# A change to a kernel

A Trainium2 kernel in raw Bass. Each change is traced through the code before it is run; then its result is given, and at the end why.

## The inputs

The reference program's inputs, by name, type and shape:

~~~text
x: float32 [32, 32, 256]
ctx_1024: float32 [32, 257, 256]
mask_1x1xSxS2_fk1: float32 [1, 1, 32, 257]
L0_xattn_Wq: float32 [256, 256]
L0_xattn_bq: float32 [256]
L0_xattn_Wk: float32 [256, 256]
L0_xattn_bk: float32 [256]
L0_xattn_Wv: float32 [256, 256]
L0_xattn_bv: float32 [256]
L0_xattn_Wo: float32 [256, 256]
L0_xattn_bo: float32 [256]
L0_attn_Wqkv: float32 [256, 768]
L0_attn_conv_w: float32 [256, 16, 4]
L0_attn_conv_b: float32 [256]
L0_attn_null_k: float32 [1, 1, 256]
L0_attn_null_v: float32 [1, 1, 256]
L0_attn_W_out: float32 [256, 256]
L0_attn_b_out: float32 [256]
L0_ffn_router_w: float32 [8, 256]
L0_ffn_w1: float32 [8, 1024, 256]
L0_ffn_b1: float32 [8, 1024]
L0_ffn_w2: float32 [8, 256, 1024]
L0_ffn_b2: float32 [8, 256]
L1_xattn_Wq: float32 [256, 256]
L1_xattn_Wk: float32 [256, 256]
L1_xattn_Wv: float32 [256, 256]
L1_xattn_Wo: float32 [256, 256]
L1_xattn_q_norm_w: float32 [16]
L1_xattn_k_norm_w: float32 [16]
L1_ffn_w_gate: float32 [256, 8]
L1_ffn_w1: float32 [8, 256, 512]
L1_ffn_w3: float32 [8, 256, 512]
L1_ffn_w2: float32 [8, 512, 256]
~~~

## The kernel

This version passes the check below. Parts that the changes do not touch are left out, as marked.

~~~python
from contextlib import ExitStack
import concourse.bass as bass
import numpy as np
from concourse import mybir
F32 = mybir.dt.float32
U32 = mybir.dt.uint32
I32 = mybir.dt.int32
ALU = mybir.AluOpType
ACT = mybir.ActivationFunctionType
AX_X = mybir.AxisListType.X
P = 128
B, T, D = 32, 32, 256
S = 257
NH, HD = 16, 16
KC = D // P
NT = B * T // P
QB = P // T
QS = QB * S
LASTKEY = S - 1
KW2 = LASTKEY // P
# ... lines 21 to 26 left out
NTILE = (TOPK * TOK + E_ * (P - 1)) // P
# ... lines 28 to 32 left out
ROOT_STEPS = 12
# ... lines 34 to 46 left out
HG = 3
# ... lines 48 to 50 left out
def shape_constants():
# ... lines 52 to 69 left out
    def rope(pos, theta):
        freqs = np.float32(theta) ** (-np.arange(0, HD, 2, dtype=np.float32) / np.float32(HD))
        ang = pos.astype(np.float32)[:, None] * freqs[None]
        return np.concatenate([np.cos(ang), np.cos(ang), -np.sin(ang), np.sin(ang)], 1) * HD ** 0.5
# ... lines 74 to 100 left out
def perceiver_block(nc, io, out):
    ctx = ExitStack()
    with ctx:
        def sb(name, shape, dt=F32):
# ... lines 105 to 108 left out
        upper = ctx.enter_context(nc.psum_tensor("upper", [P, 4, 512], F32))
        bank = [lower[:, i, :] for i in range(4)] + [upper[:, i, :] for i in range(4)]
# ... lines 111 to 125 left out
        wo = [sb(f"wo{l}", [P, KC, D]) for l in range(2)]
# ... lines 127 to 132 left out
        ropew = sb("ropew", [P, 2 * HD * (2 + KW2)])
# ... lines 134 to 140 left out
            def take(self, *shape):
                n = int(np.prod(shape))
                v = arena[:, self.at:self.at + n]
                self.at += n
                assert self.at <= 26000, self.at
                if len(shape) == 1:
                    return v
                names = "abcd"[:len(shape)]
                return v.rearrange(f"p ({' '.join(names)}) -> p {' '.join(names)}",
                                   **{m: s for m, s in zip(names, shape)})
# ... lines 151 to 178 left out
        xs = [Signals(sem, f"cross{l}_") for l in range(2)]
        selfs = [Signals(sem, f"self{l}_") for l in range(2)]
        ms = Signals(sem, "experts_")
        OF = [len(range(k, NTILE, EB)) for k in range(EB)]
        ar = Arena()
        ctxb = [ar.take(KC, QS) for _ in range(2)]
# ... lines 185 to 213 stand in the diff
        rowmax = [xsmall[:, 24 + 4 * i:28 + 4 * i] for i in range(2)]
        root_v = sb("root_v", [P, NT * NH])
        root_t = sb("root_t", [P, NT * NH])
        root_y = sb("root_y", [P, NT * NH], I32)
# ... lines 218 to 228 stand in the diff
            k2 = (k + c) % 2
            pair = (n + c - k2) // 2 if isinstance(n, int) else it + (k + c - k2) // 2
            return n + c, k2, (j + by) % QB, pair
        def there(n):
            return not isinstance(n, int) or 0 <= n < NT
        def batch(n, j):
            return QB * n + j
# ... lines 236 to 240 left out
        ar = Arena()
# ... lines 242 to 256 left out
        ar = Arena()
# ... lines 258 to 263 left out
        ar = Arena()
        HC = (H0 // P, H1 // P)
        EW = (KC * H0 + H0 // P * D, 2 * KC * H1 + H1 // P * D)
# ... lines 267 to 304 left out
        def _(sp):
# ... lines 306 to 336 left out
            def expert_traffic(l):
                q = ms
                base = l * NTILE
# ... lines 340 to 384 left out
        def after(eng, sem, value):
            if not isinstance(value, int) or value > 0:
                eng.wait_ge(sem, value)
        def slots(eng, slot, first, last=None):
# ... lines 389 to 419 left out
        def _(pe):
            mm = nc.tensor.matmul
# ... lines 422 to 431 left out
            def cross(l, early=False):
# ... lines 433 to 440 left out
                def last_keys():
                    for c in range(KC):
                        ins = mm(bank[7][0:B, 0:D], ctxl[:, c, :], wkv[l][:, c, 0:D], start=(c == 0), stop=(c == KC - 1))
                    ins.then_inc(q["lastkeys"], 1)
                def turn_last_keys():
                    pe.wait_ge(q["lastkeys"], 5)
# ... lines 447 to 464 stand in the diff
                        if l == 0:
                            o, a, v = bank[6 + w][:, 0:S], wkv[l][:, c, w * P:w * P + P], ctxb[k2][:, c, j2 * S:j2 * S + S]
                        else:
                            o, a, v = bank[6 + w][:, 0:D], ctxb[k2][:, c, j2 * S + w * P:j2 * S + w * P + P], wkv[l][:, c, 0:D]
                        ins = mm(o, a, v, start=(c == 0), stop=(c == KC - 1))
                    ins.then_inc(q["kw"], 1)
                def turn_keys(n, k, j, it, w):
# ... lines 472 to 484 stand in the diff
                def values(n, k, j, it, w):
# ... lines 486 to 498 stand in the diff
                    ins.then_inc(q["vw"], 1)
                def scores(n, k, j, it):
                    n2, k2, j2, pair = ahead(n, k, j, it, 1)
                    if not there(n2):
                        return
                    b2 = batch(n2, j2)
                    if l == 0:
                        pe.wait_ge(q["kc"], KW2 * b2 + KW2)
# ... lines 507 to 529 left out
                    ins.then_inc(q["turnw"], 1)
                def weigh(n, k, j, it):
                    if not there(n):
                        return
                    b = batch(n, j)
# ... lines 535 to 542 stand in the diff
                            for i in range(4):
                                mm(bank[5][32 * i:32 * i + 32, 64 * c:64 * c + 64],
                                   vb[j % 2][:, w, c * P + 32 * i:c * P + 32 * i + 32], probT[j % 2][:, w, i, 64 * c:64 * c + 64],
                                   start=(w == 0), stop=(w == KW2 - 1))
# ... lines 547 to 575 stand in the diff
                        m, h = divmod(i, 2)
                        pe.wait_ge(ln_copied, 4 * 0 + 2 * h + 2)
                        after(pe, q["qc"], i - 1)
                        for c in range(KC):
                            ins = mm(bank[4 + i % 2][:, :], wq[0][:, c, m * P:m * P + P], xnT[:, c, h * 512:h * 512 + 512],
# ... lines 581 to 586 left out
                elif early:
# ... lines 588 to 591 left out
                    pe.wait_ge(q["lastkeys"], 2)
                    slots(pe, slot, -KEYS_AHEAD[l], 1 - EARLY)
                    return
                else:
# ... lines 596 to 613 left out
                    pe.wait_ge(q["lastkeys"], 7)
# ... lines 615 to 634 left out
            def self_short():
                q = selfs[0]
                def project(i):
                    m, h = ITEMS[i]
                    after(pe, q["prc"], i - 1)
                    for c in range(KC):
                        ins = mm(bank[4 + i % 2][:, :], wqkv[:, c, m * P:m * P + P], xnT[:, c, h * 512:h * 512 + 512],
                                 start=(c == 0), stop=(c == KC - 1))
                    ins.then_inc(q["prw"], 1)
# ... lines 644 to 648 left out
                def values(n):
                    after(pe, q["vbd"], n)
                    after(pe, q["normed"], n - 1)
                    for c in range(KC):
                        ins = nc.tensor.transpose(bank[0][0:KG, c * P:c * P + P], vcT[:, c, n, :, :].rearrange("p r k -> p (r k)"),
                                                  ident)
                    ins.then_inc(q["vrw"], 1)
# ... lines 656 to 662 left out
                def turns(n):
                    pe.wait_ge(q["exp"], n + 1)
                    after(pe, q["ptc"], n)
                    flat = sc[n % 2].rearrange("p h k -> p (h k)")
# ... lines 667 to 670 left out
                def weigh(n):
                    pe.wait_ge(q["ptc"], n + 1)
                    pe.wait_ge(q["vbd"], min(n + 2, NT))
                    for a in range(2 * HG):
                        at, end = HG * HD * a, min(HG * HD * (a + 1), D)
                        ins = mm(bank[0][:, D + at:D + end], scT[n % 2][0:KG, a, :], vbd[n % 2][0:KG, at:end],
                                 start=True, stop=True)
                    ins.then_inc(q["pvw"], 1)
                def turn_back(n):
                    pe.wait_ge(q["normed"], n + 1)
                    after(pe, q["avc"], n)
                    flat = av[n % 2].rearrange("p h d -> p (h d)")
# ... lines 683 to 732 left out
            def self_gram():
# ... lines 734 to 755 left out
                def weigh(n):
                    pe.wait_ge(q["keptv"], 2 * n + 2)
                    pe.wait_ge(q["keptg"], 2 * n + 2)
                    after(pe, q["outc"], n)
                    for r in range(GH):
                        for g in range(4):
                            ins = mm(bank[2][PAD * g:PAD * g + PAD, r * P:r * P + P], xpad[:, n, 4 * r + g, :],
                                     gram[g][n % 2][:, r, :], start=True, stop=True)
                    ins.then_inc(q["pvw"], 1)
# ... lines 765 to 782 left out
            def experts(l, s):
                q = ms
                base = l * NTILE
# ... lines 786 to 815 left out
                def hidden(m, k, it):
                    pe.wait_ge(q["xsc"], base + m + 1)
                    pe.wait_ge(q[f"w{k}"], (32 if l == 0 else 16) * (2 * l * OF[k] + it + 1))
                    for half in range(2):
# ... lines 820 to 823 left out
                        for i in range(4):
                            for c in range(KC):
                                at = c * H0 + (4 * half + i) * P if l == 0 else half * KC * H1 + c * H1 + i * P
# ... lines 827 to 829 left out
                def lower(m, k):
                    pe.wait_ge(q["upc"], 2 * base + (2 if l == 0 else 1) * (m + 1))
                    after(pe, q["dnc"], base + m - 1)
                    for i in range(nh):
                        at = EW[l] - nh * D + i * D
                        ins = mm(bank[4 + k % 2][:, 0:D], eh[k % 2][:, i, :], ew[k][:, at:at + D], start=(i == 0), stop=(i == nh - 1))
                    ins.then_inc(q["dnw"], 1)
                def ahead(by, m, k, it):
                    return m + by, (k + by) % EB, it + (k + by) // EB
# ... lines 839 to 862 left out
        def _(act):
            copy = ACT.Copy
            A = nc.scalar.activation
            def ln_root(s):
                act.wait_ge(ln_var, s + 1)
                A(ln_sd[:, :], ln_ve[:, :], ACT.Sqrt).then_inc(ln_std, 1)
            def ln_copy(s):
                for b in range(4):
                    act.wait_ge(ln_turned, 4 * TURNS[s] + b + 1)
                    A(xnT[:, :, 256 * b:256 * b + 256].rearrange("p c (t q) -> p t c q", t=2),
                      bank[b][:, :].rearrange("p (t c q) -> p t c q", t=2, c=KC), copy).then_inc(ln_copied, 1)
            def cross(l, early=False):
                q = xs[l]
                def last_values():
                    act.wait_ge(q["lvw"], 1)
                    for m in range(KC):
                        raw = bank[6][:, m * B:m * B + B]
                        if l == 0:
                            ins = A(vlast[l][:, m, :], raw, ACT.Identity, bias=vec[:, V_BV + m:V_BV + m + 1])
                        else:
                            ins = A(vlast[l][:, m, :], raw, copy)
# ... lines 884 to 893 stand in the diff
                def squares(n, k, j, it):
                    n2, k2, j2, pair = ahead(n, k, j, it, SUMS_AHEAD)
                    if l == 0 or not there(n2):
                        return
# ... lines 898 to 904 stand in the diff
                        return
                    b2 = batch(n2, j2)
                    act.wait_ge(q["tw"], KW2 * b2 + w + 1)
                    after(act, q["scores"], b2 - 1)
                    A(ktb[j2 % 2][:, :, w * P:w * P + P], bank[6 + w][:, 0:D].rearrange("p (c r) -> p c r", c=KC), copy)\
                        .then_inc(q["tc"], 1)
                def values(n, k, j, it, w):
                    n2, k2, j2, pair = ahead(n, k, j, it, 1)
                    if not there(n2):
                        return
                    b2 = batch(n2, j2)
                    act.wait_ge(q["vw"], KW2 * b2 + w + 1)
                    after(act, q["pvw"], b2 - 1)
                    A(vb[j2 % 2][:, w, :], bank[6 + w][:, 0:D], copy).then_inc(q["vc"], 1)
                def exps(n, k, j, it, half):
                    n2, k2, j2, pair = ahead(n, k, j, it, 1)
                    if not there(n2):
                        return
                    b2 = batch(n2, j2)
                    act.wait_ge(q["negmax"], 2 * b2 + half + 1)
                    if half == 0:
                        after(act, q["turnw"], KW2 * (b2 - 1))
                        after(act, q["share"], b2 - 1)
                    for i in (2 * half, 2 * half + 1):
                        src = prob[j2 % 2][:, i, :] if l == 0 else bank[i][:, 0:S]
                        A(prob[j2 % 2][:, i, :], src, ACT.Exp, bias=negmax[j2 % 2][:, i:i + 1],
                          accum_out=rowsum[j2 % 2][:, i:i + 1]).then_inc(q["probs"], 1)
                def turned(n, k, j, it):
                    if not there(n):
                        return
                    b = batch(n, j)
                    act.wait_ge(q["turnw"], KW2 * b + 1)
                    after(act, q["pvw"], b - 1)
                    A(probT[j % 2][:, 0, :, :].rearrange("p i q -> p (i q)"), bank[4][:, :], copy).then_inc(q["turnc"], 1)
                def shared(n, k, j, it):
                    if not there(n):
                        return
                    b = batch(n, j)
                    act.wait_ge(q["pvw"], b + 1)
# ... lines 944 to 959 stand in the diff
                        act.wait_ge(q["qw"], i + 1)
                        A(qT[:, m, h * 512:h * 512 + 512], bank[4 + i % 2][:, :], ACT.Identity,
                          bias=vec[:, V_BQ + m:V_BQ + m + 1]).then_inc(q["qc"], 1)
                    last_values()
                    slots(act, slot, -KEYS_AHEAD[l])
                elif early:
                    last_values()
                    act.wait_ge(q["lastkeys"], 2)
                    A(lsq[0:B, :], lraw[0:B, :], ACT.Square).then_inc(q["lastkeys"], 1)
                    slots(act, slot, -KEYS_AHEAD[l], 1 - EARLY)
                else:
                    qsq = outT.rearrange("p c n -> p (c n)").rearrange("p (t d) -> p t d", t=NT)
                    for t in range(NT):
                        act.wait_ge(q["qw"], t + 1)
                        A(qsq[:, t, :], bank[4 + t % 2][:, 0:D], ACT.Square)
                        A(xn[:, t, :], bank[4 + t % 2][:, 0:D], copy).then_inc(q["qc"], 1)
                    act.wait_ge(q["lastkeys"], 6)
                    A(klast[:, :, :], bank[5][:, 0:KC * B].rearrange("p (c b) -> p c b", c=KC), copy).then_inc(q["lastkeys"], 1)
                    slots(act, slot, 1 - EARLY, -1)
                    for b in range(4):
                        act.wait_ge(q["qtw"], b + 1)
                        A(qT[:, :, 256 * b:256 * b + 256].rearrange("p c (t q) -> p t c q", t=2),
                          bank[b][:, :].rearrange("p (t c q) -> p t c q", t=2, c=KC), copy).then_inc(q["qtc"], 1)
                    slots(act, slot, -1)
            def fold_output():
                q = selfs[0]
                act.wait_ge(q["wow"], 1)
                A(woT.rearrange("p c d -> p (c d)"), bank[4][:, :], copy).then_inc(q["wfc"], 1)
                for i in range(KC):
                    act.wait_ge(q["wfw"], i + 1)
                    A(wf[:, i, :], bank[5 + i][:, :], copy).then_inc(q["wfc"], 1)
            def self_short():
                q = selfs[0]
                def projected(i):
                    m, h = ITEMS[i]
                    act.wait_ge(q["prw"], i + 1)
                    A((qT, kT, vT)[m // 2][:, m % 2, h * 512:h * 512 + 512], bank[4 + i % 2][:, :], copy).then_inc(q["prc"], 1)
                def compressed(kind, c):
                    act.wait_ge(q["cvw"], KC * kind + c + 1)
# ... lines 999 to 1007 left out
                def exps(n):
                    act.wait_ge(q["sub"], n + 1)
                    v = sc[n % 2][:, 0:NH, :].rearrange("p h k -> p (h k)")
                    A(v, v, ACT.Exp).then_inc(q["exp"], 1)
                def turned(n):
                    act.wait_ge(q["ptw"], n + 1)
                    after(act, q["pvw"], n - 1)
                    A(scT[n % 2].rearrange("p a q -> p (a q)")[0:KG, :],
                      upper[:, 2:4, :].rearrange("p j c -> p (j c)")[0:KG, 0:2 * HG * P], copy).then_inc(q["ptc"], 1)
                def turned_back(n):
                    act.wait_ge(q["avw"], n + 1)
                    after(act, q["aw"], n - 1)
                    A(avT[n % 2].rearrange("p c q -> p (c q)"), bank[1][:, 0:D], copy).then_inc(q["avc"], 1)
# ... lines 1021 to 1042 left out
            def self_gram():
                q = selfs[1]
                def turned(t):
                    if t >= NT:
                        return
                    act.wait_ge(q["turnw"], t + 1)
                    A(xpadT[:, :, t * P:t * P + P], bank[t % 2][:, :].rearrange("p (r q) -> p r q", q=P), copy)\
                        .then_inc(q["turnc"], 1)
                def exps(n, g):
                    if n >= NT:
                        return
                    act.wait_ge(q["sw"], 2 * n + g // 2 + 1)
                    after(act, q["pvw"], n - 1)
                    A(gram[g][n % 2].rearrange("p r q -> p (r q)"), upper[:, g, :], ACT.Exp, scale=HD ** -0.5)\
                        .then_inc(q["exp"], 1)
# ... lines 1058 to 1071 left out
            def experts(l):
                q = ms
                base = l * NTILE
# ... lines 1075 to 1106 left out
        def _(dve):
# ... lines 1108 to 1113 left out
            def ln(s):
# ... lines 1115 to 1124 left out
                V.tensor_scalar(ln_ve[:, :], ln_mv[:, :, 1], 1e-5, None, ALU.add).then_inc(ln_var, 1)
                dve.wait_ge(ln_std, s + 1)
                mine(V.reciprocal(ln_rs[:, :], ln_sd[:, :]))
                for t in range(NT):
                    to, of = xn[:, t, :], x[:, t, :]
                    if s == 4:
                        to, of = xpad[:, t, :, 0:HD], of.rearrange("p (h d) -> p h d", d=HD)
                    V.tensor_scalar(to, of, ln_mv[:, t, 0:1], ln_rs[:, t:t + 1], ALU.subtract, ALU.mult).then_inc(ln_norm, 1)
            def finish(ins, q, t):
                ins.then_inc(x_ready if t == NT - 1 else q, 1)
            def cross(l, early=False):
                q = xs[l]
                def maxima(n, k, j, it):
                    n2, k2, j2, pair = ahead(n, k, j, it, 1)
# ... lines 1139 to 1146 left out
                    for half in range(2):
                        two = slice(2 * half, 2 * half + 2)
                        if l == 0:
# ... lines 1150 to 1154 left out
                            dve.wait_ge(q["masked"], 4 * b2 + 2 * half + 2)
                            V.tensor_scalar(negmax[p][:, two], rowmax[p][:, two], -1.0, None, ALU.mult).then_inc(q["negmax"], 1)
# ... lines 1157 to 1159 left out
                def shares(n, k, j, it):
                    if not there(n):
                        return
                    b, p = batch(n, j), j % 2
                    dve.wait_ge(q["probs"], 4 * b + 4)
                    V.reciprocal(rcp[p], rowsum[p]).then_inc(q["recip"], 1)
                    dve.wait_ge(q["recip"], b + 1)
                    after(dve, q["pvw"], b - 1)
                    V.tensor_tensor(share[p], const[:, C_SAME:C_SAME + 32].unsqueeze(1).to_broadcast([P, 4, 32]),
                                    rcp[p].unsqueeze(2).to_broadcast([P, 4, 32]), ALU.mult).then_inc(q["share"], 1)
                def turned(n, k, j, it):
                    if not there(n):
                        return
                    b = batch(n, j)
                    dve.wait_ge(q["turnw"], KW2 * b + 2)
                    after(dve, q["pvw"], b - 1)
                    V.tensor_copy(probT[j % 2][:, 1, :, :].rearrange("p i q -> p (i q)"), bank[4][:, :]).then_inc(q["turnc"], 1)
                def merge(n, k, j):
# ... lines 1178 to 1182 left out
                     .then_inc(q["merge"], 1)
                    dve.wait_ge(q["merge"], 2 * b + 1)
                    V.tensor_tensor(merged, pairs[:, :, 0, :], pairs[:, :, 1, :], ALU.add).then_inc(q["merge"], 1)
                    dve.wait_ge(q["merge"], 2 * b + 2)
                    V.tensor_tensor(attended[k][:, :, T * j:T * j + T], merged,
                                    vlast[l][:, :, bass.ds(b, 1)].to_broadcast([P, KC, T]), ALU.add).then_inc(q["outc"], 1)
# ... lines 1189 to 1195 stand in the diff
                    ins.then_inc(q["xa"], 1)
# ... lines 1197 to 1262 stand in the diff
                    for t in range(NT):
                        ins = V.tensor_tensor(x[:, t, :], x[:, t, :], bo_bc[:, :], ALU.add)
                    mine(ins)
                    slots(dve, slot, -KEYS_AHEAD[l])
                elif early:
                    dve.wait_ge(q["lastkeys"], 1)
                    V.tensor_copy(lraw[0:B, :], bank[7][0:B, 0:D]).then_inc(q["lastkeys"], 1)
                    dve.wait_ge(q["lastkeys"], 3)
                    mine(V.tensor_reduce(lss[0:B, :], lsq[0:B, :].rearrange("p (h d) -> p h d", d=HD), AX_X, ALU.add))
                    inv_root(lr[0:B, :], lss[0:B, :], NH, mine, B)
                    V.tensor_tensor(lsq[0:B, :].rearrange("p (h d) -> p h d", d=HD), lraw[0:B, :].rearrange("p (h d) -> p h d", d=HD),
                                    lr[0:B, :].unsqueeze(2).to_broadcast([B, NH, HD]), ALU.mult).then_inc(q["lastkeys"], 1)
                    slots(dve, slot, -KEYS_AHEAD[l], 1 - EARLY)
                    return
                else:
# ... lines 1278 to 1280 left out
                    h3 = lambda v: v.rearrange("p (a d) -> p a d", d=HD)
                    bc = lambda v, n: v.unsqueeze(1).to_broadcast([P, NT * NH, n])
# ... lines 1283 to 1290 left out
                    V.tensor_tensor(q0, q1, q2, ALU.add).then_inc(q["qrope"], 1)
# ... lines 1292 to 1294 left out
            def self_short():
                q = selfs[0]
                heads = lambda n: sc[n % 2][:, 0:NH, :]
                def values(n):
                    dve.wait_ge(q["vrw"], n + 1)
                    after(dve, q["pvw"], n - 1)
                    V.tensor_tensor(vbd[n % 2][0:KG, :], bank[0][0:KG, 0:D], const[0:KG, C_HEAD:C_HEAD + D], ALU.mult)\
                     .then_inc(q["vbd"], 1)
# ... lines 1303 to 1317 left out
                def norm(n):
                    dve.wait_ge(q["pvw"], n + 1)
                    after(dve, q["avw"], n - 1)
                    V.tensor_tensor(av[n % 2], bank[0][:, D:2 * D].rearrange("p (h d) -> p h d", d=HD),
                                    srcp[:, :].unsqueeze(2).to_broadcast([P, NH, HD]), ALU.mult).then_inc(q["normed"], 1)
# ... lines 1323 to 1333 left out
                for i in range(4):
                    kind, c = divmod(i, 2)
                    first = (kcT[:, c, :, 0:1] if kind == 0 else
# ... lines 1337 to 1352 left out
            def self_gram():
                q = selfs[1]
                def turned(t):
                    if t >= NT:
                        return
                    dve.wait_ge(q["turnw"], t + 1)
                    V.tensor_copy(xpadT[:, :, t * P:t * P + P], bank[t % 2][:, :].rearrange("p (r q) -> p r q", q=P))\
                     .then_inc(q["turnd"], 1)
# ... lines 1361 to 1383 left out
            def experts(l, s):
                q = ms
                base = l * NTILE
# ... lines 1387 to 1425 left out
                flat = lambda v: v.rearrange("p t e -> p (t e)")
# ... lines 1427 to 1453 left out
                V.tensor_scalar(tile_expert[:, :], tilef[:, :], float(E_ - 1), None, ALU.min).then_inc(routed, 1)
                if l == 0:
# ... lines 1456 to 1458 left out
                    for t in range(NT):
                        dve.wait_ge(q["cwb"], t + 1)
                        V.tensor_tensor(x[:, t, :], x[:, t, :], bank[4 + t % 2][:, 0:D], ALU.add).then_inc(q["cwbc"], 1)
                def turned(m, k):
                    dve.wait_ge(q["xst"], base + m + 1)
                    V.tensor_copy(exT[k % 2].rearrange("p c q -> p (c q)"), bank[0][:, 0:D]).then_inc(q["xsc"], 1)
                def prod(m, k):
                    if l == 1:
                        dve.wait_ge(q["silu"], m + 1)
                        dve.wait_ge(q["upw"], 2 * base + 2 * m + 2)
                        V.tensor_tensor(eh[k % 2][:, 0:nh, :].rearrange("p c q -> p (c q)"), bank[2][:, :], esilu[k % 2],
                                        ALU.mult).then_inc(q["upc"], 1)
                def outputs(m, k, it):
                    after(dve, q[f"ys{k % 2}"], 16 * (l * (OF[k % 2] + OF[k % 2 + 2]) + EB // 2 * it + k // 2))
                    dve.wait_ge(q["dnw"], base + m + 1)
# ... lines 1474 to 1501 left out
                ln(s)
                (lambda: cross(0), self_short, lambda: experts(0, 2),
                 lambda: cross(1), self_gram, lambda: experts(1, 5))[s]()
        @block.gpsimd
        def _(pool):
            G = nc.gpsimd
# ... lines 1508 to 1522 stand in the diff
                        return
# ... lines 1524 to 1532 stand in the diff
                        return
                    b2 = batch(n2, j2)
                    after(pool, q["scores"], b2 - 1)
                    G.tensor_copy(ktb[j2 % 2][:, :, LASTKEY:S], klast[:, :, bass.ds(b2, 1)]).then_inc(q["kl"], 1)
                def differ(n, k, j, it):
                    n2, k2, j2, pair = ahead(n, k, j, it, DIFF_AHEAD[l])
# ... lines 1539 to 1541 left out
                    pool.wait_ge(q[f"ctx{k2}"], 16 * (pair + 1))
                    after(pool, q["vw"], KW2 * (b2 - 2 * QB + 1))
                    of = ctxb[k2][:, :, j2 * S:j2 * S + S]
                    G.tensor_tensor(dctx[k2][:, :, j2, :], of[:, :, 0:LASTKEY],
                                    of[:, :, LASTKEY:S].to_broadcast([P, KC, LASTKEY]), ALU.subtract).then_inc(q["dc"], 1)
                def spread(n, k, c):
                    after(pool, q["scores"], QB * (n - 1))
                    G.tensor_tensor(xq[k][:, c, :, :, :],
# ... lines 1550 to 1552 left out
                                    ALU.mult).then_inc(q["qbd"], 1)
# ... lines 1554 to 1563 left out
                else:
                    pool.wait_ge(normw_loaded, 16)
                    for base, m_, dst in ((C_RQ, 1, 0), (C_RK, KW2 + 1, 32)):
                        which = 0 if base == C_RQ else 1
                        tab = const[:, base:base + 32 * m_].rearrange("p (m k) -> p m k", k=32)
                        o = ropew[:, dst:dst + 32 * m_].rearrange("p (m k) -> p m k", k=32)
                        for a, b, wa in ((0, 16, 0), (16, 24, 8), (24, 32, 0)):
                            wv = normw[:, which, wa:wa + b - a].unsqueeze(1).to_broadcast([P, m_, b - a])
                            ins = G.tensor_tensor(o[:, :, a:b], tab[:, :, a:b], wv, ALU.mult)
                            own.inc(ins)
# ... lines 1574 to 1580 stand in the diff
                    slots(pool, slot, -TURN_AHEAD, 0)
                    pool.wait_ge(q["qtc"], 4)
                for c in range(KC):
                    spread(0, 0, c)
                slots(pool, slot, 0)
            def self_short():
# ... lines 1587 to 1591 left out
                G.memset(mark[:, :], 0.0).then_inc(blanked, 1)
                pool.wait_ge(wa_loaded, 48)
                G.tensor_tensor(bdw.rearrange("p a (h o) -> p a h o", o=HD),
                                cw[:, :, :].unsqueeze(2).to_broadcast([P, KC * CF, 8, HD]),
                                const[:, C_HM1:C_HM1 + 8].unsqueeze(1).unsqueeze(3).to_broadcast([P, KC * CF, 8, HD]),
                                ALU.mult).then_inc(q["bdw"], 1)
# ... lines 1598 to 1606 left out
            def self_gram():
# ... lines 1608 to 1612 left out
                G.memset(mark[:, :], 0.0).then_inc(q["pads"], 1)
                for n in range(NT):
                    for g in (1, 3):
                        pool.wait_ge(q["exp"], 4 * n + g + 1)
                        v = gram[g][n % 2]
                        G.tensor_tensor(v, v, keep.unsqueeze(1).to_broadcast([P, GH, P]), ALU.mult).then_inc(q["keptg"], 1)
            def experts(l, s):
                q = ms
                base = l * NTILE
# ... lines 1622 to 1624 left out
                at = lambda i, t: bass.IndirectOffsetOnAxis(ap=slot[:, i, t:t + 1], axis=0)
# ... lines 1626 to 1678 left out
~~~

## The check

Each version is built for the chip and then run in the instruction-level simulator with its race detector on. The run must end, and the outputs must be finite and agree with the reference within bounds. A version can fail by a data race, a semaphore race, a deadlock, NaN or inf, wrong values, a read of memory that it has not written, or a refusal by the build. The simulator fills memory that was never written with NaN and refuses most reads of bytes that still belong to an earlier tile.

## Change 1, to the kernel above

~~~diff
--- before.py
+++ after.py
@@ -185,29 +185,28 @@
         dctx = [ar.take(KC, QB, LASTKEY) for _ in range(2)]
         ktb = [ar.take(KC, S) for _ in range(2)]
         vb = [ar.take(KW2, D) for _ in range(2)]
-        kraw = [ar.take(KW2, D) for _ in range(QB)]
+        kraw = [[ar.take(KW2, D) for _ in range(QB)] for _ in range(2)]
         ksq = [ar.take(KW2, D) for _ in range(2)]
         kn = [ar.take(KW2, D) for _ in range(2)]
         krope = [ar.take(KW2, D) for _ in range(2)]
-        ka = ar.take(D)
-        kb = ar.take(D)
+        ka = ar.take(KW2, D)
+        kb = ar.take(KW2, D)
         lraw, lsq = ar.take(D), ar.take(D)
         kss = ar.take(2 * KW2, NH)
         kr = ar.take(2 * KW2, NH)
         lss, lr = ar.take(NH), ar.take(NH)
         assert ar.at < 21024
+        probT = [ar.take(KW2, 4, P) for _ in range(2)]
+        parts_of = ar.take(P)
+        assert ar.at < 21536
         ar.at = 21536
         xq = [ar.take(KC, QB, 2, T) for _ in range(2)]
         attended = [ar.take(KC, P) for _ in range(2)]
         prob = [ar.take(4, S) for _ in range(2)]
         share = [ar.take(4, 32) for _ in range(2)]
         xsmall = ar.take(64)
-        ar.at = 18000
-        probT = [ar.take(KW2, 4, P) for _ in range(2)]
         pairs = ar.take(KC, 2, T)
         merged = ar.take(KC, T)
-        parts_of = ar.take(P)
-        assert ar.at < 21024
         negmax = [xsmall[:, 4 * i:4 * i + 4] for i in range(2)]
         rowsum = [xsmall[:, 8 + 4 * i:12 + 4 * i] for i in range(2)]
         rcp = [xsmall[:, 16 + 4 * i:20 + 4 * i] for i in range(2)]
@@ -218,11 +217,10 @@
         qss = root_t
         qr = sb("qr", [P, NT * NH])
         rope_q = ropew[:, 0:32]
-        def rope_k(m):
-            return ropew[:, 32 + 32 * m:64 + 32 * m]
-        KEYS_AHEAD = (2, 6)
-        DIFF_AHEAD = (2, 5)
-        SUMS_AHEAD, NORM_AHEAD, ROPE_AHEAD, TURN_AHEAD = 5, 4, 3, 2
+        KEYS_AHEAD = (2, 7)
+        DIFF_AHEAD = (2, 6)
+        SUMS_AHEAD, NORM_AHEAD, ROPE_AHEAD, TURN_AHEAD = 6, 4, 3, 2
+        HALF_STEPS = ROOT_STEPS // 2
         EARLY = 3
         def ahead(n, k, j, it, by):
             c = (j + by) // QB
@@ -447,18 +445,23 @@
                     for c in range(KC):
                         ins = nc.tensor.transpose(bank[5][:, c * B:c * B + B], lraw[0:B, c * P:c * P + P], ident[0:B, 0:B])
                     ins.then_inc(q["lastkeys"], 1)
-                def values_before(b, w):
-                    after(pe, q["vc"], KW2 * b + w + 1)
+                def emptied_before(n, k, j, w, kind):
+                    b = batch(n, j)
+                    n2, _, j2, _ = ahead(n, k, j, 0, TURN_AHEAD)
+                    n3, _, j3, _ = ahead(n, k, j, 0, KEYS_AHEAD[l])
+                    if kind == "values" and there(n3):
+                        pe.wait_ge(q["kc"], KW2 * batch(n3, j3) + w + 1)
+                    elif kind != "turned" and l == 1 and there(n2):
+                        pe.wait_ge(q["tc"], KW2 * batch(n2, j2) + w + 1)
+                    elif not isinstance(b, int) or b >= 0:
+                        after(pe, q["vc"], KW2 * b + w + 1)
+                    else:
+                        after(pe, q["kc"], KW2 * (batch(n3, j3) - 1) + w + 1)
                 def keys(n, k, j, it, w):
                     n2, k2, j2, pair = ahead(n, k, j, it, KEYS_AHEAD[l])
                     if not there(n2):
                         return
-                    b, b2 = batch(n, j), batch(n2, j2)
-                    if isinstance(b, int) and b <= 0:
-                        after(pe, q["kc"], KW2 * (b2 - 1) + w + 1)
-                        if l == 1:
-                            after(pe, q["tc"], KW2 * (b - 1 + TURN_AHEAD) + w + 1)
-                    values_before(b, w)
+                    emptied_before(n, k, j, w, "keys")
                     if w == 0:
                         pe.wait_ge(q[f"ctx{k2}"], 16 * (pair + 1))
                     for c in range(KC):
@@ -472,13 +475,8 @@
                     n2, k2, j2, pair = ahead(n, k, j, it, TURN_AHEAD)
                     if not there(n2):
                         return
-                    b, b2 = batch(n, j), batch(n2, j2)
-                    n3, _, j3, _ = ahead(n, k, j, it, KEYS_AHEAD[l])
-                    if there(n3):
-                        pe.wait_ge(q["kc"], KW2 * batch(n3, j3) + w + 1)
-                    else:
-                        values_before(b, w)
-                    pe.wait_ge(q["krope"], KW2 * b2 + w + 1)
+                    emptied_before(n, k, j, w, "turned")
+                    pe.wait_ge(q["krope"], batch(n2, j2) + 1)
                     for c in range(KC):
                         ins = nc.tensor.transpose(bank[6 + w][:, c * P:c * P + P], krope[j2 % 2][:, w, c * P:c * P + P], ident)
                     ins.then_inc(q["tw"], 1)
@@ -486,13 +484,10 @@
                     n2, k2, j2, pair = ahead(n, k, j, it, 1)
                     if not there(n2):
                         return
-                    b, b2 = batch(n, j), batch(n2, j2)
-                    n3, _, j3, _ = ahead(n, k, j, it, KEYS_AHEAD[l] if l == 0 else TURN_AHEAD)
-                    if there(n3):
-                        pe.wait_ge(q["kc" if l == 0 else "tc"], KW2 * batch(n3, j3) + w + 1)
-                    else:
-                        values_before(b, w)
-                    pe.wait_ge(q["dc"], b2 + 1)
+                    emptied_before(n, k, j, w, "values")
+                    if w == 1 and j == 1:
+                        after(pe, q["xa"], n)
+                    pe.wait_ge(q["dc"], batch(n2, j2) + 1)
                     for c in range(KC):
                         ins = mm(bank[6 + w][:, 0:D], dctx[k2][:, c, j2, w * P:w * P + P], wkv[l][:, c, D:2 * D],
                                  start=(c == 0), stop=(c == KC - 1))
@@ -535,8 +530,6 @@
                     pe.wait_ge(q["vc"], KW2 * b + KW2)
                     pe.wait_ge(q["share"], b + 1)
                     after(pe, q["outc"], b)
-                    if j == 1:
-                        after(pe, q["xa"], n)
                     pe.wait_ge(q["turnc"], KW2 * b + 2)
                     for c in range(KC):
                         for w in range(KW2):
@@ -547,29 +540,36 @@
                     for i in range(4):
                         ins = mm(bank[5][32 * i:32 * i + 32, P:2 * P], share[j % 2][:, i, :], ident, start=True, stop=True)
                     ins.then_inc(q["pvw"], 1)
-                def project(n, k, j):
-                    if j != 1 or (isinstance(n, int) and n == 0):
-                        return
-                    output(n - 1, k ^ 1)
                 def output(n, k):
-                    pe.wait_ge(q["outc"], QB * n + QB + (1 if not isinstance(n, int) or n + 1 < NT else 0))
+                    if not isinstance(n, int) or n < NT - 1:
+                        n2, _, j2, _ = ahead(n + 1, k ^ 1, 1, 0, KEYS_AHEAD[l])
+                        if there(n2):
+                            pe.wait_ge(q["kc"], KW2 * batch(n2, j2) + KW2)
+                        else:
+                            pe.wait_ge(q["vc"], KW2 * (batch(n + 1, 1) + 1))
+                    else:
+                        pe.wait_ge(q["vc"], KW2 * B)
+                    pe.wait_ge(q["outc"], QB * n + QB)
                     for c in range(KC):
-                        ins = mm(bank[5][:, 0:D], attended[k][:, c, :], wo[l][:, c, :], start=(c == 0), stop=(c == KC - 1))
+                        ins = mm(bank[7][:, 0:D], attended[k][:, c, :], wo[l][:, c, :], start=(c == 0), stop=(c == KC - 1))
                     ins.then_inc(q["ow"], 1)
                 def slot(n, k, j, it):
                     turns(n, k, j, it, 0)
+                    if l == 1:
+                        turn_keys(n, k, j, it, 0)
+                        turn_keys(n, k, j, it, 1)
                     scores(n, k, j, it)
-                    if there(n):
-                        project(n, k, j)
                     keys(n, k, j, it, 0)
                     turns(n, k, j, it, 1)
                     keys(n, k, j, it, 1)
-                    if l == 1:
-                        turn_keys(n, k, j, it, 0)
-                        turn_keys(n, k, j, it, 1)
                     values(n, k, j, it, 0)
-                    weigh(n, k, j, it)
-                    values(n, k, j, it, 1)
+                    if j == 1 and there(n) and not (isinstance(n, int) and n == 0):
+                        output(n - 1, k ^ 1)
+                        weigh(n, k, j, it)
+                        values(n, k, j, it, 1)
+                    else:
+                        values(n, k, j, it, 1)
+                        weigh(n, k, j, it)
                 if l == 0:
                     pe.wait_ge(wx_loaded[l], 48)
                     for i in range(4):
@@ -884,10 +884,14 @@
                     ins.then_inc(q["lvc"], 1)
                 def keys(n, k, j, it, w):
                     n2, k2, j2, pair = ahead(n, k, j, it, KEYS_AHEAD[l])
-                    if l == 1 or not there(n2):
+                    if not there(n2):
                         return
                     b2 = batch(n2, j2)
                     act.wait_ge(q["kw"], KW2 * b2 + w + 1)
+                    if l == 1:
+                        after(act, q["kn"], b2 - 2 * QB + 1)
+                        A(kraw[k2][j2][:, w, :], bank[6 + w][:, 0:D], copy).then_inc(q["kc"], 1)
+                        return
                     after(act, q["scores"], b2 - 1)
                     A(ktb[j2 % 2][:, w, :], bank[6 + w][:, 0:S], ACT.Identity, bias=vec[:, V_BK + w:V_BK + w + 1])\
                         .then_inc(q["kc"], 1)
@@ -898,7 +902,7 @@
                     b2 = batch(n2, j2)
                     act.wait_ge(q["kc"], KW2 * b2 + KW2)
                     after(act, q["ss"], b2 - 1)
-                    A(ksq[j2 % 2], kraw[j2], ACT.Square).then_inc(q["sq"], 1)
+                    A(ksq[j2 % 2], kraw[k2][j2], ACT.Square).then_inc(q["sq"], 1)
                 def turned_keys(n, k, j, it, w):
                     n2, k2, j2, pair = ahead(n, k, j, it, TURN_AHEAD)
                     if l == 0 or not there(n2):
@@ -944,16 +948,20 @@
                     A(parts_of, bank[5][:, P:2 * P], copy).then_inc(q["partc"], 1)
                 def slot(n, k, j, it):
                     turned(n, k, j, it)
-                    squares(n, k, j, it)
-                    keys(n, k, j, it, 0)
-                    exps(n, k, j, it, 0)
-                    keys(n, k, j, it, 1)
                     turned_keys(n, k, j, it, 0)
                     turned_keys(n, k, j, it, 1)
+                    exps(n, k, j, it, 0)
+                    keys(n, k, j, it, 0)
+                    keys(n, k, j, it, 1)
                     exps(n, k, j, it, 1)
+                    squares(n, k, j, it)
                     values(n, k, j, it, 0)
-                    shared(n, k, j, it)
-                    values(n, k, j, it, 1)
+                    if j == 1 and there(n) and not (isinstance(n, int) and n == 0):
+                        shared(n, k, j, it)
+                        values(n, k, j, it, 1)
+                    else:
+                        values(n, k, j, it, 1)
+                        shared(n, k, j, it)
                 if l == 0:
                     for i in range(4):
                         m, h = divmod(i, 2)
@@ -1189,7 +1197,7 @@
                 def added(n):
                     dve.wait_ge(q["ow"], n + 1)
                     xv = x.rearrange("p t d -> p (t d)")[:, bass.ds(n * D, D)]
-                    ins = V.tensor_tensor(xv, xv, bank[5][:, 0:D], ALU.add)
+                    ins = V.tensor_tensor(xv, xv, bank[7][:, 0:D], ALU.add)
                     if isinstance(n, int) and n == NT - 1:
                         ins.then_inc(x_ready, 1)
                         return
@@ -1197,66 +1205,60 @@
                     dve.wait_ge(q["xa"], n + 1)
                     V.bn_stats(ln_stats.rearrange("p t s -> p (t s)")[:, bass.ds(n * 6, 6)],
                                x.rearrange("p t d -> p (t d)")[:, bass.ds(n * D, D)])
-                def keys(n, k, j, it, w):
-                    n2, k2, j2, pair = ahead(n, k, j, it, KEYS_AHEAD[l])
-                    if l == 0 or not there(n2):
-                        return
-                    b2 = batch(n2, j2)
-                    dve.wait_ge(q["kw"], KW2 * b2 + w + 1)
-                    V.tensor_copy(kraw[j2][:, w, :], bank[6 + w][:, 0:D]).then_inc(q["kc"], 1)
+                def roots(n2, two, half):
+                    step = iter(range(1 + half * HALF_STEPS, 1 + (half + 1) * HALF_STEPS))
+                    def rooted(ins):
+                        ins.then_inc(q["root"], 1)
+                        dve.wait_ge(q["root"], ROOT_STEPS * (2 * n2 + two) + next(step))
+                    flat = lambda v: v.rearrange("p t h -> p (t h)")
+                    inv_root(flat(kr), flat(kss), 2 * KW2 * NH, rooted, halves=(half,))
                 def norms(n, k, j, it):
                     heads = lambda v: v.rearrange("p (h d) -> p h d", d=HD)
                     n2, k2, j2, pair = ahead(n, k, j, it, SUMS_AHEAD)
                     if there(n2):
                         b2 = batch(n2, j2)
+                        dve.wait_ge(q["sq"], b2 + 1)
                         half = j2 % 2 * KW2
-                        dve.wait_ge(q["sq"], b2 + 1)
-                        if half == 0:
-                            after(dve, q["root"], ROOT_STEPS * (2 * n2 + j2 // 2))
                         V.tensor_reduce(kss[:, half:half + KW2, :].rearrange("p w h -> p (w h)"),
                                         ksq[j2 % 2].rearrange("p w (h d) -> p (w h) d", d=HD), AX_X, ALU.add).then_inc(q["ss"], 1)
-                        if half:
+                        if j2 % 2 == 1:
                             dve.wait_ge(q["ss"], b2 + 1)
-                            step = iter(range(1, ROOT_STEPS + 1))
-                            base = ROOT_STEPS * (2 * n2 + j2 // 2)
-                            def rooted(ins):
-                                ins.then_inc(q["root"], 1)
-                                dve.wait_ge(q["root"], base + next(step))
-                            flat = lambda v: v.rearrange("p t h -> p (t h)")
-                            inv_root(flat(kr), flat(kss), 2 * KW2 * NH, rooted)
+                            roots(n2, j2 // 2, 0)
                     n2, k2, j2, pair = ahead(n, k, j, it, NORM_AHEAD)
                     if there(n2):
                         b2 = batch(n2, j2)
-                        after(dve, q["krope"], KW2 * (b2 - 1))
+                        if j2 % 2 == 0:
+                            roots(n2, j2 // 2, 1)
+                        after(dve, q["krope"], b2 - 1)
                         dve.wait_ge(q["kc"], KW2 * b2 + KW2)
                         V.tensor_tensor(kn[j2 % 2].rearrange("p w (h d) -> p (w h) d", d=HD),
-                                        kraw[j2].rearrange("p w (h d) -> p (w h) d", d=HD),
+                                        kraw[k2][j2].rearrange("p w (h d) -> p (w h) d", d=HD),
                                         kr[:, j2 % 2 * KW2:j2 % 2 * KW2 + KW2, :].rearrange("p w h -> p (w h)").unsqueeze(2)
                                         .to_broadcast([P, KW2 * NH, HD]), ALU.mult).then_inc(q["kn"], 1)
-                def inv_root(dst, src, w, step, r=P):
+                def inv_root(dst, src, w, step, r=P, halves=(0, 1)):
                     v, t = root_v[0:r, 0:w], root_t[0:r, 0:w]
                     yi = root_y[0:r, 0:w]
                     y = yi.bitcast(F32)
-                    step(V.tensor_scalar(v, src, 1e-6 * HD, None, ALU.add))
-                    step(V.tensor_scalar(yi, v.bitcast(I32), 1, None, ALU.logical_shift_right))
-                    step(V.tensor_scalar(yi, yi, -1.0, float(0x5f3759df - 2 ** 31), ALU.mult, ALU.add))
+                    if 0 in halves:
+                        step(V.tensor_scalar(v, src, 1e-6 * HD, None, ALU.add))
+                        step(V.tensor_scalar(yi, v.bitcast(I32), 1, None, ALU.logical_shift_right))
+                        step(V.tensor_scalar(yi, yi, -1.0, float(0x5f3759df - 2 ** 31), ALU.mult, ALU.add))
                     for i in range(3):
-                        step(V.scalar_tensor_tensor(t, v, 0.5, y, ALU.mult, ALU.mult))
-                        step(V.tensor_tensor(t, t, y, ALU.mult))
-                        step(V.scalar_tensor_tensor(dst if i == 2 else y, t, 1.5, y, ALU.subtract, ALU.mult))
+                        if (0 if i == 0 else 1) in halves:
+                            step(V.scalar_tensor_tensor(t, v, 0.5, y, ALU.mult, ALU.mult))
+                            step(V.tensor_tensor(t, t, y, ALU.mult))
+                            step(V.scalar_tensor_tensor(dst if i == 2 else y, t, 1.5, y, ALU.subtract, ALU.mult))
                 def slot(n, k, j, it):
                     n0, k0, j0, _ = ahead(n, k, j, it, -1)
+                    shares(n, k, j, it)
+                    maxima(n, k, j, it)
                     if there(n0):
                         merge(n0, k0, j0)
-                    shares(n, k, j, it)
+                    turned(n, k, j, it)
+                    if l == 1:
+                        norms(n, k, j, it)
                     if j == 1 and there(n) and not (isinstance(n, int) and n == 0):
                         added(n - 1)
-                    maxima(n, k, j, it)
-                    keys(n, k, j, it, 0)
-                    turned(n, k, j, it)
-                    keys(n, k, j, it, 1)
-                    if l == 1:
-                        norms(n, k, j, it)
                 if l == 0:
                     dve.wait_ge(mask_loaded, 16 * (QB + 1))
                     mine(V.tensor_scalar(negmask[:, :], negmask[:, :], -1e9, None, ALU.mult))
@@ -1508,15 +1510,16 @@
             own = Tally(pool_own)
             def cross(l):
                 q = xs[l]
-                def rope(dst, src, r, table, sem_name, base):
-                    h3 = lambda v: v.rearrange("p (h d) -> p h d", d=HD)
-                    bc = lambda v: v[0:r, :].unsqueeze(1).to_broadcast([r, NH, v.shape[-1]])
-                    src3, kb3 = h3(src), h3(kb[0:r, :])
-                    G.tensor_tensor(kb3[:, :, 0:8], src3[:, :, 8:16], bc(table[:, HD:HD + 8]), ALU.mult).then_inc(q["turned"], 1)
-                    G.tensor_tensor(kb3[:, :, 8:16], src3[:, :, 0:8], bc(table[:, HD + 8:2 * HD]), ALU.mult).then_inc(q["turned"], 1)
-                    G.tensor_tensor(h3(ka[0:r, :]), src3, bc(table[:, 0:HD]), ALU.mult).then_inc(q["turned"], 1)
+                def rope(dst, src, r, first, m, sem_name, base):
+                    h4 = lambda v: v.rearrange("p w (h d) -> p w h d", d=HD)
+                    table = ropew[0:r, 32 + 32 * first:32 + 32 * (first + m)].rearrange("p (w k) -> p w k", k=2 * HD)
+                    bc = lambda a, b: table[:, :, a:b].unsqueeze(2).to_broadcast([r, m, NH, b - a])
+                    of, turned, straight = h4(src), h4(kb[0:r, 0:m, :]), h4(ka[0:r, 0:m, :])
+                    G.tensor_tensor(turned[:, :, :, 0:8], of[:, :, :, 8:16], bc(HD, HD + 8), ALU.mult).then_inc(q["turned"], 1)
+                    G.tensor_tensor(turned[:, :, :, 8:16], of[:, :, :, 0:8], bc(HD + 8, 2 * HD), ALU.mult).then_inc(q["turned"], 1)
+                    G.tensor_tensor(straight, of, bc(0, HD), ALU.mult).then_inc(q["turned"], 1)
                     pool.wait_ge(q["turned"], 3 * base + 3)
-                    G.tensor_tensor(dst, ka[0:r, :], kb[0:r, :], ALU.add).then_inc(q[sem_name], 1)
+                    G.tensor_tensor(dst, ka[0:r, 0:m, :], kb[0:r, 0:m, :], ALU.add).then_inc(q[sem_name], 1)
                 def rotate(n, k, j, it):
                     n2, k2, j2, pair = ahead(n, k, j, it, ROPE_AHEAD)
                     if l == 0 or not there(n2):
@@ -1524,9 +1527,8 @@
                     b2 = batch(n2, j2)
                     pool.wait_ge(q["kn"], b2 + 1)
                     after(pool, q["tw"], KW2 * (b2 - 1))
-                    for w in range(KW2):
-                        after(pool, q["krope"], KW2 * b2 + w)
-                        rope(krope[j2 % 2][:, w, :], kn[j2 % 2][:, w, :], P, rope_k(w), "krope", KW2 * b2 + w + 1)
+                    after(pool, q["krope"], b2)
+                    rope(krope[j2 % 2], kn[j2 % 2], P, 0, KW2, "krope", b2 + 1)
                 def last_column(n, k, j, it):
                     n2, k2, j2, pair = ahead(n, k, j, it, TURN_AHEAD)
                     if l == 0 or not there(n2):
@@ -1574,7 +1576,7 @@
                     pool.wait_ge(pool_own, own.n)
                     G.memset(mark[:, :], 0.0).then_inc(q["rw"], 1)
                     pool.wait_ge(q["lastkeys"], 4)
-                    rope(lraw[0:B, :], lsq[0:B, :], B, rope_k(KW2), "lastkeys", 0)
+                    rope(lraw[0:B, :].unsqueeze(1), lsq[0:B, :].unsqueeze(1), B, KW2, 1, "lastkeys", 0)
                     pool.wait_ge(q["lastkeys"], 5)
                     slots(pool, slot, -KEYS_AHEAD[l], -TURN_AHEAD)
                     pool.wait_ge(q["lastkeys"], 7)
~~~

### Trace

1. The hunks in order.
 - Arena: `kraw` becomes 2×QB tiles, `ka` and `kb` widen to (KW2, D), `probT` and `parts_of` move, and `pairs` and `merged` move.
 - Constants: `KEYS_AHEAD` (2,7), `DIFF_AHEAD` (2,6), `SUMS_AHEAD` 6, and new `HALF_STEPS`.
 - PE: `emptied_before` replaces `values_before` (semaphores kc, tc, vc, banks 6 and 7). krope now counts one per batch. The `xa` wait moves from `weigh` to `values`. `output` moves from bank 5 to bank 7. The slot order changes.
 - ACT: for l=1 it now copies keys into `kraw[k2][j2]`. The slot order changes.
 - DVE: `added` reads bank 7, `keys` goes, and `inv_root` is split over two slots (root, kss, kr, root_v, root_y). The slot order changes.
 - Pool: `rope` does both halves at once (turned, krope), and the `lastkeys` call is reshaped.

2. Arena in elements. ctxb 4112, dctx to 8208, ktb to 9236, vb to 10260, kraw +4096 to 14356, ksq to 15380, kn to 16404, krope to 17428, ka and kb to 18452, lraw and lsq to 18964, kss and kr to 19092, lss and lr to 19124. 19124 < 21024 holds. probT +2048 gives 21172 and parts_of gives 21300, under 21536. From 21536: xq 22560, attended 23072, prob 25128, share 25384, xsmall 25448, pairs 25576, merged 25640, under 26000. Whether another phase keeps live data in 21024..21300 depends on lines 242 to 263 and 267 to 304, left out.

3. `kraw` reuse. At linear slot b, ACT writes batch b+7 after `after(act, q["kn"], b2 - 2 * QB + 1)`, a count of b. The overwritten batch is b-1, whose normalisation is the b-th kn increment. Its ACT Square came earlier, and that kn increment depends on the sq chain. Closed by that wait.

4. `dctx` reuse. At slot b Pool writes batch b+6 over batch b-2 and waits vw ≥ 2(b-1), which covers batches 0..b-2. Closed.

5. Rope counts. The `lastkeys` call gives turned 1..3 with base 0. Batch b2 gives three more, and the wait is 3(b2+1)+3. krope is now one per batch: PE waits `batch(n2, j2) + 1`, and DVE waits b2-1 before overwriting kn[j2 % 2]. The widest operands are [r, m, 16, 8], four dimensions, all in SBUF, legal for GpSimd. ka and kb are reused only after `after(pool, q["krope"], b2)`, or after lastkeys 5 for the first batch. Closed.

6. Split root counts. Half 0 issues 3+3 = 6 steps and half 1 issues 6, matching `ROOT_STEPS = 12`. Slot s runs half 0 when batch s+6 is odd. Slot s+1 runs half 1 for batch s+5, the same pair. kss is fully read at half 0's first step, which is waited on, so its next reduction is safe.

7. Does anything disturb `root_v` and `root_y` between the halves? Early slots are -7..-3, because `slots(..., -KEYS_AHEAD[l], 1 - EARLY)` ends where the main call begins at -2. Slot -3 runs half 0 for batches 2 and 3, and slot -2 runs half 1. The query norm belongs between the early call and the main slots, with `qss = root_t` and `qr` of the same width. Its root call and its place relative to slot -2 are in lines 1278 to 1294, left out. If it comes first, batches 2 and 3 are scaled by the queries' roots. This stays a strong suspicion of wrong values.

8. Progress in a middle slot, b = 13. PE: turns(0), turn_keys 15, scores 14, keys 20, values(0) 14, output(2), weigh 13, values(1) 14. output(2) needs outc 12, given by DVE merge of batch 11 in slot 12. weigh needs share 14 and turnc 28, both produced before DVE's `added`. values(1) needs xa 3, which DVE gives at the end of the slot after ow 3. DVE's norms there need sq 20, from ACT squares, which precede ACT's wait for pvw. No cycle.

9. Bank 6 and 7 handoffs through `emptied_before`, l=1, slot 13. turn_keys waits vc 2·13+w+1, which is the values of batch 13 copied out. keys waits tc 2·15+w+1. values waits kc 2·20+w+1. Each names the last user of bank 6+w, apart from `output` in bank 7. At b<0, the turned case waits for kc of the previous keys. Closed for the regular slots.

10. `output` in bank 7, slot 13. `n2` is batch 20, which exists, so the wait is kc ≥ 42. ACT's keys(1) comes after turned_keys(1) in its queue, and ScalarE's queue is strict FIFO as the Trainium skill's PSUM page says. The last user of bank 7 is that key copy. Closed here. The result is read by DVE, and values(1) waits xa before overwriting it. Closed.

11. Is the last user of bank 7 still covered once keys run out? Take n = 6, j = 1, slot 25. `ahead(6, k, 1, 0, 7)` gives c = 2, n2 = 8, and `there` is false. `keys(…,1)` issues nothing. But `turn_keys(n, k, j, it, 1)` has batch 27, which exists, and transposes `krope` into `bank[6 + 1]`. ACT must read that bank with `A(ktb[...], bank[6 + w][:, 0:D]...)`, giving tc 56.
 `output(5)` takes the else branch: `pe.wait_ge(q["vc"], KW2 * (batch(n + 1, 1) + 1))`, which is vc ≥ 52. That is the copy of values for batch 25, made in slot 24, before this transpose was even issued, and turn_keys already waited for it. It then waits outc ≥ 24, from the merge of batch 23.

12. Does another PE wait between the transpose and output(5) imply tc ≥ 56? Scores handle batch 26, whose turned keys were copied in slot 24; its waits are partly in lines 507 to 529, left out, but batch 27's copy is not its operand. turns(1) concerns bank 4 and ACT's `turned`, which precedes turned_keys in ACT's slot. values(0) goes to `emptied_before(..., "values")` with n3 absent, n2 present, l = 1: tc ≥ 2·27+0+1 = 55. This is one short: it covers the copy from bank 6, while the bank 7 copy is the 56th. dc comes from Pool and orders nothing of ACT's slot 25. Only `values(…,1)` waits tc 56, and it stands after output in the j = 1 order.
 So the PE matmul into `bank[7][:, 0:D]` is unordered with ACT's read of the same columns. The same happens at slot 29, where batch 31's w = 1 copy is tc 64 and output(6) sees at most 63.

13. What follows from it. TensorE write against ScalarE read in one bank and the same quadrants is the pair that the Trainium skill's PSUM page names as a collision, with wrong data for the reader. Even without exact overlap in time, the write-after-read has no edge. The old code put output in bank 5, so this hazard is new. For l = 0 there are no turned keys, so vc or kc is the true last user and that side closes. The last call, output(7), waits vc ≥ 64, later than every tc wait, and closes.

14. Weighing. The missing tc wait at slots 25 and 29 of the second cross layer is present on every schedule and fully shown by printed lines; a race detector meets it during the run. The clobbered root state would only surface as wrong values in a comparison afterwards, and rests on unseen placement. Space, counts and progress close. The forecast is a data race on PSUM bank 7 between `output` and ACT's `turned_keys` read.

Verdict before the run: it fails with a data race (chance of passing: 6 in 100).

### Result

The version failed with a data race.

~~~text
PsumBankConflict: PSUM bank conflict (core 0): PE WRITE(upper) and the earlier Activation READ(upper) both use PSUM bank 7, partitions 0-31, and nothing orders them: the earlier instruction is Activation instruction #968 and engine PE is only synchronized with Activation instructions through #967.
Prior Instruction I-8001 : ACT Activation wait:S[cross1_scores]>=26 out=[dt.float32@arena_set+8850:[[26000, 128], [257, 2], [1, 128]]] in=[dt.float32@upper_set+1536:[[2048, 128], [1, 256]], 0, 1, 0] func=ActivationFunctionType.Copy  update:S[cross1_tc]++1
Current Instruction I-4909 :  PE Matmult wait:S[cross1_outc]>=24 out=[dt.float32@upper_set+1536:[[2048, 128], [1, 256]]] in=[dt.float32@wo1_set:[[512, 128], [1, 256]], dt.float32@arena_set+22816:[[26000, 128], [1, 128]]] start_tensor_calc=True stop_tensor_calc=False tile_size=(128, 128) tile_position=(0, 0) 
~~~

## Trying a fix

Steps 11 and 12 found it: Activation #968 is the `turned_keys` copy for batch 27, w = 1, which makes `cross1_tc` 56; PE knows only #967. I-4909 is `output(5)`, waiting `cross1_outc` 24. Its `else` needs tc. Step 7's root state is likely a second fault, so key roots get their own tiles.

~~~diff
--- before.py
+++ after.py
@@ -196,4 +196,6 @@
         kr = ar.take(2 * KW2, NH)
         lss, lr = ar.take(NH), ar.take(NH)
+        key_v = ar.take(2 * KW2 * NH)
+        key_y = ar.take(2 * KW2 * NH).bitcast(I32)
         assert ar.at < 21024
         probT = [ar.take(KW2, 4, P) for _ in range(2)]
@@ -547,5 +549,5 @@
                             pe.wait_ge(q["kc"], KW2 * batch(n2, j2) + KW2)
                         else:
-                            pe.wait_ge(q["vc"], KW2 * (batch(n + 1, 1) + 1))
+                            pe.wait_ge(q["tc"], KW2 * batch(n + 1, 1 + TURN_AHEAD) + KW2)
                     else:
                         pe.wait_ge(q["vc"], KW2 * B)
@@ -1237,6 +1239,7 @@
                                         .to_broadcast([P, KW2 * NH, HD]), ALU.mult).then_inc(q["kn"], 1)
                 def inv_root(dst, src, w, step, r=P, halves=(0, 1)):
-                    v, t = root_v[0:r, 0:w], root_t[0:r, 0:w]
-                    yi = root_y[0:r, 0:w]
+                    split = len(halves) == 1
+                    v, t = (key_v if split else root_v)[0:r, 0:w], root_t[0:r, 0:w]
+                    yi = (key_y if split else root_y)[0:r, 0:w]
                     y = yi.bitcast(F32)
                     if 0 in halves:
~~~

At slots 25 and 29 output now waits tc 56 and 64, the last copies out of bank 7. ACT makes them before anything that needs output, and their inputs precede output in PE's queue, so no cycle appears. The two root tiles take 128 elements: lower part 19252, `parts_of` ends at 21428, both asserts hold. Left-out tenants of the arena near 21024 to 21428, or another unseen ordering, remain the risk. Chance of passing: 77 in 100.

The patched version passed the check.

The passing run confirms the `tc` wait: `output` now follows the last copy out of bank 7, and no second fault showed; the patched version was not run on a chip. It cures the fault and adds no order beyond the missing edge. It gives up 128 arena elements for `key_v` and `key_y`. That hunk guesses at left-out lines and no run tested it alone, so the root fault stays unproven.

## Why change 1 failed

What decides is a write after a read across engines in one PSUM bank: the writer has to be ordered after the bank's last reader, by the count that this reader raises or by a later one that implies it, and an older count of the same engine does not stand for it. The run's bank check and the Trainium skill's PSUM page give the rule. Before the change `output` wrote bank 5, which `turned_keys` does not read. On a chip the data could be wrong whenever the two overlap; that was not run.

The trace in hindsight. The forecast of the trace was right, and steps 11 and 12 decided it. Two remarks beside the decision are inexact. Step 14 calls the missing wait fully shown by printed lines, although step 12 had noted that the waits of `scores` are partly left out. Step 5 calls [r, m, 16, 8] the widest operands, but `straight` is [r, m, 16, 16]; it too has four dimensions, so the conclusion stands.

Step 2's sum is supported in part by the message: offset 8850 matches `ktb`, and 22816 matches `attended`, counted from the fixed restart at 21536. The sums for the tiles between `ktb` and that restart are not tested by it. Its doubt about other phases' data rests on left-out lines.

Step 7's second fault also rests on left-out lines, the query normalisation, and no run settles it. The failing run stopped at the bank conflict, and the patched version gives the split key roots tiles of their own, so whether the split alone would have given wrong values was not run.

To carry over. When an output is moved into a PSUM bank that several producers share, list the bank's last user for each stage of the loop, the tail included where one producer has run out and another has not, and check that a wait covers that user's copy, directly or through a later count.
